# A change to a kernel

A Trainium2 kernel in raw Bass. Each change is traced through the code before it is run; then its result is given, and at the end why.

## The inputs

From the reference program:

~~~python
kernel_name = 'mk_perceiver_d1_seqx_r4_b5f8c8'
~~~

The reference program's inputs, by name, type and shape:

~~~text
x: float32 [64, 32, 256]
ctx_768: float32 [64, 257, 192]
L0_xattn_Wq: float32 [256, 256]
L0_xattn_bq: float32 [256]
L0_xattn_Wk: float32 [192, 256]
L0_xattn_bk: float32 [256]
L0_xattn_Wv: float32 [192, 256]
L0_xattn_bv: float32 [256]
L0_xattn_Wo: float32 [256, 256]
L0_xattn_bo: float32 [256]
L0_attn_W: float32 [256, 256]
L0_attn_proj: float32 [256]
L0_attn_concat_w: float32 [256, 512]
L0_attn_concat_b: float32 [256]
L0_ffn_Wg: float32 [8, 256]
L0_ffn_W1: float32 [8, 1024, 256]
L0_ffn_b1: float32 [8, 1024]
L0_ffn_Wo: float32 [256, 512]
L0_ffn_bo: float32 [256]
~~~

## The kernel

This version passes the check below. Parts that the changes do not touch are left out, as marked.

~~~python
from contextlib import ExitStack
import numpy as np
import concourse.bass as bass
from concourse import mybir
ALU = mybir.AluOpType
ACT = mybir.ActivationFunctionType
AX = mybir.AxisListType
F32 = mybir.dt.float32
F32R = mybir.dt.float32r
F16 = mybir.dt.float16
I32 = mybir.dt.int32
T, NQ, C, CK, NK = 64, 32, 256, 192, 257
NKP = 258
NT = T * NQ
NTILE = NT // 128
# ... lines 16 to 24 left out
C_ID = 0
# ... lines 26 to 56 left out
def build(nc, d, out, vx_d, y_d, g_d):
    ctx = ExitStack()
    with ctx:
        def sem(name):
            return ctx.enter_context(nc.semaphore(name))
        B = [ctx.enter_context(nc.psum_tensor(f"bank{i}", [128, 512], F32)) for i in range(8)]
        top = [0]
        def area(start, end):
            top[0] = [BASE + int(start * KB), BASE + int(end * KB)]
        def put(name, shape, dt=F32):
            size = 2 if dt == F16 else 4
            for n in shape[1:]:
                size *= n
            size = -(-size // 32) * 32
            at, end = top[0]
            assert at + size <= end, (name, at + size - end)
            top[0][0] += size
            return nc.alloc_sbuf_tensor_at(name, shape, dt, offset=at)
        area(0, 27)
        cst = put("cst", [128, C_END])
        xb = put("xb", [128, NTILE, C])
        bcol = put("bcol", [128, 8])
        bcc = put("bcc", [128, 3, C])
# ... lines 80 to 97 left out
        Wo = put("Wo", [128, 2, C])
        WaR = put("WaR", [128, 2, 2, C], F32R)
        WcR = put("WcR", [128, 2, 2, 2 * C], F32R)
        ident = cst[:, C_ID:C_ID + 128]
# ... lines 102 to 167 left out
        wA = put("wA", [128, 2, 2 * C])
        wH = put("wH", [128, 2, 2 * C], F32R)
        wL = put("wL", [128, 2, 2 * C], F32R)
        Wq = put("Wq", [128, 2, C])
        base = put("base", [128, C])
# ... lines 173 to 176 left out
        Mb = put("Mb", [128, 2, C])
# ... lines 178 to 194 left out
        xa = xb
        cf = cst
        gm = cf[:, C_GM:C_GM + 4]
        om = cf[:, C_OM:C_OM + 4]
# ... lines 199 to 205 stand in the diff
            return [WcR[:, w, n - 1, :] for w in range(2)]
        with nc.Block() as block:
            @block.sync
            def _(sp):
# ... lines 210 to 217 left out
                for i, w in enumerate(("Wk", "Wv")):
                    o = i * C
                    sp.dma_start(wA[:, 0, o:o + C], d[w][0:128, :]).then_inc(s_w, 16)
                    sp.dma_start(wA[0:64, 1, o:o + C], d[w][128:192, :]).then_inc(s_w, 16)
                    sp.dma_start(wA[64:128, 1, o:o + C], d[w][128:192, :]).then_inc(s_w, 16)
# ... lines 223 to 235 left out
                sp.dma_start(bcc[:, :, :], bcast(d["brow"], 128)).then_inc(s_w3, 16)
# ... lines 237 to 245 left out
                for w in range(2):
                    sp.dma_start(bass.AP(tensor=vx_d.tensor, offset=w * 4 * T * 260,
# ... lines 248 to 258 left out
                for j in range(2, NPAIR):
# ... lines 260 to 270 left out
                    if j == 22:
                        sp.wait_ge(s_t0, 8)
                        sp.dma_start(xb[0:64, :, :], xbd[0]).then_inc(s_xb, 16)
                        sp.dma_start(xb[64:128, :, :], xbd[1]).then_inc(s_xb, 16)
            @block.gpsimd
            def _(g):
# ... lines 277 to 283 left out
                def rstd(c):
# ... lines 285 to 288 left out
                    g.tensor_tensor(rs[:, k], mv[:, k, 1], epw[:, 0, k], ALU.add).then_inc(s_ep, 1)
# ... lines 290 to 299 left out
                def split(j, n):
# ... lines 301 to 306 left out
                    if n < 2:
                        g.tensor_scalar(hA[:, b, n, :, :], cx[:, b, n, :, :], 1.0, None, ALU.mult).then_inc(s_hi, 1)
# ... lines 309 to 317 left out
                def spread(i):
# ... lines 319 to 322 left out
                    g.tensor_tensor(QH[:, i % 2, :, :].rearrange("p g (h q) -> p g h q", h=4),
                                    qh[:, :, i, :].unsqueeze(2).broadcast_to([128, 4, 4, NQ]),
                                    gm.unsqueeze(1).unsqueeze(3).broadcast_to([128, 4, 4, NQ]), ALU.mult
                                    ).then_inc(s_qb, 1)
                    g.tensor_tensor(QL[:, i % 2, :, :].rearrange("p g (h q) -> p g h q", h=4),
                                    ql[:, :, i, :].unsqueeze(2).broadcast_to([128, 2, 4, NQ]),
                                    gm.unsqueeze(1).unsqueeze(3).broadcast_to([128, 2, 4, NQ]), ALU.mult
# ... lines 330 to 332 left out
                for i in range(T):
# ... lines 334 to 359 left out
                    if 47 <= i < 47 + NTILE:
                        m = i - 47
                        g.tensor_tensor(xb[:, m, :], xb[:, m, :], base[:, :], ALU.add).then_inc(s_xbb, 1)
                        g.wait_ge(s_xbb, m + 1)
            @block.vector
            def _(v):
# ... lines 366 to 372 left out
                def xnorm(c):
                    v.wait_ge(s_mv, 4 * c + 4)
                    v.wait_ge(s_rs, c + 1)
                    for n in range(4 * c, 4 * c + 4):
                        v.tensor_scalar(xa[:, n, :], xa[:, n, :], mv[:, n, 0:1], rs[:, n:n + 1],
                                        ALU.subtract, ALU.mult).then_inc(s_xn, 1)
                def qevac(c):
                    for m in range(2):
# ... lines 381 to 383 left out
                        v.tensor_scalar(qT[:, m, :], pT[m][:, :], bcol[:, m:m + 1], 0.25, ALU.add, ALU.mult
# ... lines 385 to 409 left out
                vs = B[6][0:T, 0:C].rearrange("p (g c) -> p g c", g=4)
# ... lines 411 to 414 left out
                v.tensor_tensor(base[:, :], B[7][:, 0:C], bcc[:, 0, :], ALU.add).then_inc(s_basee, 1)
# ... lines 416 to 421 left out
                def negmax(i, p):
# ... lines 423 to 425 left out
                    v.tensor_scalar(nm[:, i % 2, 2 * p:2 * p + 2], mx[:, i % 2, 2 * p:2 * p + 2], CLAMP, -1.0,
                                    ALU.min, ALU.mult).then_inc(s_nm, 1)
                def klow(i, m):
                    v.wait_ge(s_ke, 4 * i + 2 * m + 2)
                    for gg in range(2):
                        r = slice(64 * gg, 64 * gg + 64)
                        o = slice(64 * (1 - gg), 128 - 64 * gg)
                        v.scalar_tensor_tensor(out=KS[o, i % 2, 2 * m + gg, :], in0=pP[(3 * i + m) % 2][r, 0:NKP],
                                               scalar=bcol[r, 2 + m:3 + m], in1=KS[r, i % 2, 2 * m + gg, :].bitcast(F32),
                                               op0=ALU.add, op1=ALU.subtract).then_inc(s_kl, 1)
# ... lines 436 to 445 left out
                def otsum(i):
                    v.wait_ge(s_ot, i + 1)
                    v.tensor_reduce(OT[:, :, :].rearrange("p m (b t) -> p m b t", t=T)[:, :, :, i],
                                    pO[i % 2][:, 0:C].rearrange("p (m h q) -> p m q h", m=2, h=4), AX.X, ALU.add
# ... lines 450 to 454 left out
                def rmask(i):
                    v.wait_ge(s_rc, i + 1)
                    v.tensor_tensor(rm[:, i % 2, :, :], rc[:, i % 2, :].unsqueeze(2).broadcast_to([128, 4, 4]),
                                    om.unsqueeze(1).broadcast_to([128, 4, 4]), ALU.mult).then_inc(s_rm, 1)
                def norm(i):
                    v.wait_ge(s_rm, i + 1)
                    v.tensor_tensor(Mb[:, i % 2, :].rearrange("p (g h c) -> p g h c", g=4, h=4),
                                    pO[i % 2][:, 0:260].rearrange("p (g c) -> p g c", g=4)[:, :, 0:64]
                                    .rearrange("p g (h c) -> p g h c", h=4),
                                    rm[:, i % 2, :, :].unsqueeze(3).broadcast_to([128, 4, 4, 16]), ALU.mult
# ... lines 465 to 506 left out
            def _(a):
                def qchunk(c):
                    for k in range(2):
# ... lines 510 to 512 left out
                        a.activation(xnT[:, k, :], pT[k][:, :], ACT.Copy).then_inc(s_t0e, 1)
                qchunk(0)
                for j in range(2):
                    a.wait_ge(s_cx[j], 48)
                    for n in range(2):
                        a.activation(hA[:, j, n, :, :], cx[:, j, n, :, :], ACT.Copy).then_inc(s_hi, 1)
# ... lines 519 to 527 left out
                def vevac(i):
# ... lines 529 to 532 left out
                    a.activation(Vs[:, i % 3, :, :, 0:64],
                                 pP[n % 2][:, :].rearrange("p (c g e) -> p c g e", c=2, g=4), ACT.Copy
                                 ).then_inc(s_ve, 1)
                def tevac(i):
# ... lines 537 to 540 left out
                    a.activation(PTt[:, i % 2, :], pP[n % 2][0:96, 384:512], ACT.Copy).then_inc(s_tte, 1)
                def ptevac(i, p):
                    a.wait_ge(s_t, 2 * i + p + 1)
                    a.activation(PT[:, i % 2, p, :, :].rearrange("p a b -> p (a b)"), pT[p][:, :], ACT.Copy
# ... lines 545 to 550 left out
                for i in range(-1, T + 2):
# ... lines 552 to 571 left out
                    if i in (8, 10, 28):
                        n = (8, 10, 28).index(i)
                        a.wait_ge([s_w2, s_w2, s_ws][n], [48, 48, 16][n])
                        a.activation(whalves(n)[0], wA[:, n % 2, :], ACT.Copy).then_inc(s_wsh, 1)
            @block.tensor
            def _(t):
                t.wait_ge(s_c, 48)
                def qturn(c):
                    for k in range(2):
                        if c:
                            t.wait_ge(s_pte[k], 16 * c - 10)
                        for j in range(4 * c, 4 * c + 4):
                            t.wait_ge(s_xn, j + 1)
                            mm = t.transpose(pT[k][:, 128 * (j % 4):128 * (j % 4) + 128], xa[:, j, 128 * k:128 * k + 128],
                                             ident)
# ... lines 587 to 618 left out
                def vproj(i):
                    n = 3 * i + 2
                    wait_pp(n)
                    for c in range(2):
                        for e, (x, w) in enumerate(terms((i // 2) % 2, i % 2)):
                            mm = t.matmul(pP[n % 2][:, C * c:C * c + C], x[:, 128 * c:128 * c + 128], w[:, C:2 * C],
# ... lines 625 to 637 left out
                def transp(i, p):
# ... lines 639 to 647 left out
                    for gg in range(2):
                        for c in range(2):
                            o = 256 * gg + 128 * c
                            mm = t.transpose(pT[p][:, o:o + 128], Pm[:, i % 2, 2 * p + gg, 128 * c:128 * c + 128], ident)
                    mm.then_inc(s_t, 1)
                def tail(i):
# ... lines 654 to 658 left out
                    t.transpose(pP[n % 2][0:96, 384:512], Pt[:, i % 2, :], ident).then_inc(s_tt, 1)
# ... lines 660 to 678 left out
                def gather(i):
                    t.wait_ge(s_m, i + 1)
                    for m in range(2):
                        mm = t.transpose(pO[i % 2][:, 128 * m:128 * m + 128], Mb[:, i % 2, 128 * m:128 * m + 128], ident)
# ... lines 683 to 687 left out
                for k in range(2):
                    K = 128 - 64 * k
                    mm = t.matmul(B[6][0:T, 0:C], c256[0:K, k, :], wA[0:K, k, C:2 * C], start=(k == 0), stop=(k == 1))
                mm.then_inc(s_vx, 1)
                for k in range(2):
                    mm = t.matmul(B[7][:, 0:C], bcol[:, 4 + k:5 + k].broadcast_to([128, 128]), Wo[:, k, :],
# ... lines 694 to 728 left out
        xn = put("xn", [128, 4, C])
        area(155, 207.75)
        stg = put("stg", [128, 3, 1024])
        keep3 = top[0][0]
        XY = put("XY", [128, 2, 4, 512])
# ... lines 734 to 736 left out
        AT = put("AT", [128, 4, 128])
        zs = put("zs", [128, 2, 512])
        yn = put("yn", [128, 4, C])
        gh = put("gh", [128, 2, 512])
        u_y = sem("u_y")
        u_x = sem("u_x")
# ... lines 743 to 746 left out
        u_xn = sem("u_xn")
# ... lines 748 to 760 left out
        u_ate = sem("u_ate")
        u_xy = sem("u_xy")
        u_ye = sem("u_ye")
        u_cb = sem("u_cb")
        u_o = sem("u_o")
        u_z = sem("u_z")
        u_zt = sem("u_zt")
        u_b2 = sem("u_b2")
# ... lines 769 to 772 left out
        f_yn = sem("f_yn")
        f_yd = sem("f_yd")
        f_t = sem("f_t")
        f_hi = sem("f_hi")
        f_g = sem("f_g")
# ... lines 778 to 782 left out
        w_h = sem("w_h")
        w_l = sem("w_l")
# ... lines 785 to 787 left out
        m10 = cst[:, C_M01 + 1:C_M01 + 2]
        uses = [(("y", 0, h), u_x, h + 1) for h in range(2)]
        for k in range(7):
            if 0 <= k - 1 < 4:
                uses += [(("h", k - 1, m), u_he, 2 * (k - 1) + m + 1) for m in range(2)]
            if 0 <= k - 2 < 4:
                uses += [(("at", k - 2), u_ate, k - 1)]
# ... lines 795 to 809 stand in the diff
            return B[place[key] % 8]
        def w1(q, part):
            o = (q // 2) * 4096 + part * 2048 + (q % 2) * 1024
            return W1[:, o:o + 1024]
        def load_piece(sp, q):
            if q >= NW:
                sp.wait_ge(w_l, q - NW + 1)
            sp.dma_start(stg[:, q % NW, :], d["W1T"][q // 2, 128 * (q % 2):128 * (q % 2) + 128, :]
                         ).then_inc(w_d[q % NW], 16)
        def highs(a, q):
            a.wait_ge(w_d[q % NW], 16 * (q // NW + 1))
            if q >= 10:
                a.wait_ge(u_y, 8)
            if q >= 12:
                a.wait_ge(u_xy, 16)
                a.wait_ge(u_b2, 16)
            a.activation(w1(q, 0), stg[:, q % NW, :], ACT.Copy).then_inc(w_h, 1)
# ... lines 827 to 847 stand in the diff
            def _(t):
                t.wait_ge(s_ote, T)
                t.wait_ge(s_w2, 48)
                t.wait_ge(s_wsd, 6)
                def take(*key):
                    n = place[key]
                    if n >= 8:
                        _, s, val = uses[n - 8]
                        t.wait_ge(s, val)
                    return B[n % 8]
                def attended(c):
                    for h in range(2):
                        b = take("y", c, h)
                        for jj in range(2):
                            j = 4 * c + 2 * h + jj
                            for m in range(2):
# ... lines 864 to 870 stand in the diff
                        t.wait_ge(u_tl, 2 * c + 2)
                        for m in range(2):
                            b = take("h", c, m)
                            e = 0
# ... lines 875 to 881 left out
                    if 0 <= c < 4:
                        b = take("at", c)
                        t.wait_ge(u_a, 2 * c + 2)
                        for j in range(4):
                            mm = t.transpose(b[:, 128 * j:128 * j + 128], Ab[:, c % 2, j, :], ident)
                        mm.then_inc(u_at, 1)
                    c = k - 1
                    if 0 <= c < 4:
                        b = take("s", c)
# ... lines 891 to 896 left out
                    if 0 <= c < 4:
                        for j in range(4):
                            b = take("xy", c, j)
                            e = 0
                            for h in range(2):
                                s = slice(128 * j, 128 * j + 128)
                                for x, w in ((xTh, 0), (xTh, 1), (xTl, 0)):
# ... lines 904 to 928 stand in the diff
                        t.wait_ge(f_hi, 2 * c + 2)
                        for j in range(4):
                            for h in range(2):
                                mm = t.matmul(b[:, E * j:E * j + E], gh[:, h, 128 * j:128 * j + 128], WgT[:, h, :],
                                              start=(h == 0), stop=(h == 1))
                        mm.then_inc(f_g, 1)
                    if k < 4:
                        for h in range(2):
                            b = take("t", k, h)
                            for j in range(4):
# ... lines 939 to 945 stand in the diff
                cnt = [0]
                def link(ins):
                    cnt[0] += 1
                    ins.then_inc(u_ch, 1)
# ... lines 950 to 952 left out
                def gate(c):
                    k = slice(4 * c, 4 * c + 4)
                    v.wait_ge(f_g, c + 1)
                    v.tensor_copy(gl[:, k, :], bank("g", c)[:, 0:4 * E].rearrange("p (n e) -> p n e", e=E)
                                  ).then_inc(f_gl, 1)
                    v.wait_ge(f_gl, c + 1)
                    link(v.tensor_reduce(gs[:, 0, k], gl[:, k, :], AX.X, ALU.max))
                    v.tensor_tensor(gl[:, k, :], gl[:, k, :], bc(gs[:, 0, k]), ALU.subtract).then_inc(f_gs, 1)
                def choose(c):
                    k = slice(4 * c, 4 * c + 4)
                    v.wait_ge(f_ge, c + 1)
                    link(v.tensor_reduce(gs[:, 1, k], gl[:, k, :], AX.X, ALU.add))
                    link(v.reciprocal(gs[:, 2, k], gs[:, 1, k]))
                    link(v.tensor_tensor(gl[:, k, :], gl[:, k, :], bc(gs[:, 2, k]), ALU.mult))
                    for j in range(4 * c, 4 * c + 4):
                        v.max(g8[:, j, :], gl[:, j, :]).then_inc(f_gt, 1)
                    for j in range(4 * c, 4 * c + 4):
                        v.wait_ge(f_gt, 8 * c + j - 4 * c + 1)
                        v.max_index(gi[:, j, :], g8[:, j, :], gl[:, j, :]).then_inc(f_gt, 1)
                    v.wait_ge(f_gt, 8 * c + 8)
                    link(v.tensor_copy(gs[:, 0:2, k], gi[:, k, 0:2].rearrange("p n a -> p a n")))
                    iot = cst[:, C_IOTA:C_IOTA + 8].unsqueeze(1).broadcast_to([128, 4, E])
                    v.tensor_tensor(oh[:, 0, k, :], iot, bc(gs[:, 0, k]), ALU.is_equal)
                    link(v.tensor_tensor(oh[:, 1, k, :], iot, bc(gs[:, 1, k]), ALU.is_equal))
                    link(v.tensor_tensor(Mk[:, k, :], oh[:, 0, k, :], oh[:, 1, k, :], ALU.add))
                    for j in range(4 * c, 4 * c + 4):
                        link(v.tensor_tensor(cum[:, j + 1, :], cum[:, j, :], Mk[:, j, :], ALU.add))
                    link(v.tensor_tensor(gs[:, 2, k], g8[:, k, 0], g8[:, k, 1], ALU.add))
                    link(v.tensor_scalar(gs[:, 2, k], gs[:, 2, k], 1e-9, None, ALU.add))
                    link(v.reciprocal(gs[:, 3, k], gs[:, 2, k]))
                    link(v.tensor_tensor(cmb[:, :, k], g8[:, k, 0:2].rearrange("p n a -> p a n"),
                                         gs[:, 3, k].unsqueeze(1).broadcast_to([128, 2, 4]), ALU.mult))
# ... lines 985 to 987 left out
                def first(k):
                    for h in range(2):
# ... lines 990 to 992 left out
                        v.tensor_tensor(xb[:, j:j + 2, :], bank("y", k, h)[:, :].rearrange("p (a c) -> p a c", a=2),
                                        xb[:, j:j + 2, :], ALU.add).then_inc(u_x, 1)
                    for j in range(4):
                        v.wait_ge(u_x, 2 * k + j // 2 + 1)
                        v.bn_stats(st[:, 4 * k + j, :], xb[:, 4 * k + j, :]).then_inc(u_st, 1)
# ... lines 998 to 1001 left out
                for k in range(7):
                    if k < 4:
                        v.wait_ge(u_rs, k + 1)
                        if k:
                            v.wait_ge(u_t, 2 * k)
                            v.wait_ge(u_b2, 4 * k)
                        for j in range(4):
# ... lines 1009 to 1019 stand in the diff
                        if c:
                            v.wait_ge(u_a, 2 * c)
                        for h in range(2):
                            r = slice(64 * h, 64 * h + 64)
                            v.tensor_tensor(L[r, :, :],
                                            bank("s", c)[r, :].rearrange("p (j h s) -> p j h s", h=2, s=64)[:, :, h, :],
                                            cst[r, C_MN:C_MN + 64].unsqueeze(1).broadcast_to([64, 4, 64]), ALU.add
# ... lines 1027 to 1031 left out
                    if 0 <= c < 4:
                        v.wait_ge(u_ex, c + 1)
                        link(v.tensor_reduce(sm[:, 1, :], L[:, :, :], AX.X, ALU.add))
                        link(v.reciprocal(sm[:, 2, :], sm[:, 1, :]))
                        v.wait_ge(u_az, 1)
                        for h in range(2):
                            r = slice(64 * h, 64 * h + 64)
                            v.tensor_tensor(Ab[r, c % 2, :, 64 * h:64 * h + 64], L[r, :, :],
                                            sm[r, 2, :].unsqueeze(2).broadcast_to([64, 4, 64]), ALU.mult
                                            ).then_inc(u_a, 1)
                    c = k - 2
                    if 0 <= c < 4:
                        for h in range(2):
                            v.wait_ge(u_o, 2 * c + h + 1)
# ... lines 1046 to 1048 left out
                            v.tensor_tensor(zs[:, h, :].rearrange("p (a c) -> p a c", a=2),
                                            bank("ay", c, h)[:, :].rearrange("p (a c) -> p a c", a=2),
                                            XY[:, c % 2, 2 * h:2 * h + 2, 0:C], ALU.add).then_inc(u_z, 1)
                    c = k - 2
                    if 0 <= c < 4:
                        for h in range(2):
                            v.wait_ge(u_zt, 2 * c + h + 1)
                            v.wait_ge(u_b2, 4 * c + 4)
                            j = 4 * c + 2 * h
                            v.scalar_tensor_tensor(out=xb[:, j:j + 2, :],
                                                   in0=zs[:, h, :].rearrange("p (a c) -> p a c", a=2), scalar=m01,
                                                   in1=xb[:, j:j + 2, :], op0=ALU.mult, op1=ALU.add).then_inc(u_x3, 1)
                        for j in range(4 * c, 4 * c + 4):
                            v.wait_ge(u_x3, j // 2 + 1)
                            v.bn_stats(st[:, j, :], xb[:, j, :]).then_inc(f_st, 1)
# ... lines 1064 to 1076 stand in the diff
                        v.wait_ge(f_rs, c + 1)
                        if c:
                            v.wait_ge(f_t, 2 * c)
                            v.wait_ge(f_yd, 16 * c)
                        for j in range(4):
# ... lines 1082 to 1088 stand in the diff
                g.wait_ge(s_ote, T)
                g.memset(Ab[:, :, :, :], 0.0).then_inc(u_az, 1)
                cnt = [0]
                def rstd(c, ready, done):
                    k = slice(4 * c, 4 * c + 4)
                    g.wait_ge(ready, 4 * c + 4)
                    g.tensor_tensor(rs[:, k], mv[:, k, 1], epw[:, 0, k], ALU.add).then_inc(u_e, 1)
# ... lines 1096 to 1099 left out
                for k in range(7):
                    if 0 <= k - 1 < 4:
                        c = k - 1
                        for j in range(4):
# ... lines 1104 to 1119 stand in the diff
                        for m in range(2):
                            a.wait_ge(u_h, 2 * c + m + 1)
                            if c:
                                a.wait_ge(u_sc, c)
                            a.activation(hp[:, m, :], bank("h", c, m)[:, :], ACT.Tanh).then_inc(u_he, 1)
                    c = k - 2
                    if 0 <= c < 4:
                        a.wait_ge(u_at, c + 1)
                        if c:
                            a.wait_ge(u_o, 2 * c)
                        a.activation(AT[:, :, :].rearrange("p j n -> p (j n)"), bank("at", c)[:, :], ACT.Copy
                                     ).then_inc(u_ate, 1)
                    c = k - 1
                    if 0 <= c < 4:
                        for j in range(4):
                            a.wait_ge(u_xy, 4 * c + j + 1)
                            if c >= 2:
                                a.wait_ge(u_z, 2 * (c - 1))
                            a.activation(XY[:, c % 2, j, :], bank("xy", c, j)[:, :], ACT.Copy).then_inc(u_ye, 1)
# ... lines 1139 to 1178 stand in the diff
        th = put("th", [128, E, 16])
# ... lines 1180 to 1185 stand in the diff
        area(22.375, 23.875)
        rq = put("rq", [128, 2, 2, NTILE], I32)
        rf = put("rf", [128, 2, 2, NTILE])
        ew = put("ew", [1, 2, 40], I32)
        i16 = put("i16", [128, 128], F16)
        area(26.3125, 27)
        ti = put("ti", [128, E])
        tj = put("tj", [128, 3, E])
# ... lines 1194 to 1199 stand in the diff
        zT = put("zT", [128, 2, 512])
        fo = put("fo", [128, 4, C])
        r_b = sem("r_b")
        r_p = sem("r_p")
# ... lines 1204 to 1208 left out
        r_i = sem("r_i")
# ... lines 1210 to 1229 left out
        def choice_rows(k):
            return B16[:, NTILE * k:NTILE * k + NTILE, :]
        def tb(i):
            return B[2 + i % 2]
        def ab(i):
            return [(B[4], B[5]), (B[6], B[7]), (B[0], B[1])][i % 3]
        with nc.Block() as block:
            @block.sync
            def _(sp):
# ... lines 1239 to 1245 stand in the diff
                    sp.dma_start(g_d[128 * i:128 * i + 128, :], gg[:, i % 2, :]).then_inc(e_gd[i % 2], 16)
                od = out.rearrange("t (n b) c -> n b t c", b=2)
                for j in range(NTILE):
                    sp.wait_ge(c_f, j + 1)
                    sp.dma_start(od[j], fo[:, j % 4, :]).then_inc(c_out[j % 4], 16)
                for s in c_out:
# ... lines 1252 to 1258 stand in the diff
                    g.wait_ge(r_B0, k + 1)
# ... lines 1260 to 1265 stand in the diff
                    if i >= 3:
                        g.wait_ge(e_t, i - 2)
                    g.indirect_dma_start(out=Xg[:, i % 3, :], out_offset=None, in_=y_d,
                                         in_offset=bass.IndirectOffsetOnAxis(ap=inv[:, i:i + 1], axis=0)
# ... lines 1270 to 1273 left out
                for j in range(NTILE):
                    if j >= 4:
                        g.wait_ge(c_z, j - 3)
                    for k in range(2):
                        g.indirect_dma_start(out=cg[:, j % 4, k, :], out_offset=None, in_=g_d,
                                             in_offset=bass.IndirectOffsetOnAxis(ap=pi[:, k, j:j + 1], axis=0)
                                             ).then_inc(c_g[j % 4], 16)
            def glu(v, i):
# ... lines 1282 to 1288 left out
                v.tensor_tensor(sg[:, i % 2, :], ab(i)[1][:, :], bf[:, bass.DynSlice(w + 512, 512)], ALU.add
# ... lines 1290 to 1293 left out
                v.tensor_tensor(gg[:, i % 2, :], ab(i)[0][:, :], bf[:, bass.DynSlice(w, 512)], ALU.add
# ... lines 1295 to 1297 left out
                v.tensor_tensor(gg[:, i % 2, :], gg[:, i % 2, :], sg[:, i % 2, :], ALU.mult).then_inc(e_g, 1)
            def final(v, j):
# ... lines 1300 to 1302 left out
                v.tensor_tensor(fo[:, j % 4, :], B[4 + j % 4][:, 0:C], xb[:, j, :], ALU.add).then_inc(c_f, 1)
            @block.vector
            def _(v):
# ... lines 1306 to 1316 left out
                link(v.tensor_reduce(ti[:, :], th[:, :, :], AX.X, ALU.add))
                link(v.tensor_copy(tj[:, 0, :], ti[:, :]))
                a, b = 0, 1
                for s in (1, 2, 4):
                    v.tensor_copy(tj[:, b, 0:s], tj[:, a, 0:s]).then_inc(r_c, 1)
                    cnt[0] += 1
                    link(v.tensor_tensor(tj[:, b, s:E], tj[:, a, s:E], tj[:, a, 0:E - s], ALU.add))
# ... lines 1324 to 1326 left out
                link(v.tensor_scalar(tj[:, 2, :], tj[:, 2, :], 128.0, None, ALU.mult))
                link(v.tensor_tensor(ps[:, :, :], B[0][:, 0:128].rearrange("p (n e) -> p n e", e=E),
                                     tj[:, 2, :].unsqueeze(1).broadcast_to([128, NTILE, E]), ALU.add))
                for k in range(2):
                    link(v.tensor_tensor(oh[:, k, :, :], oh[:, k, :, :], ps[:, :, :], ALU.mult))
                    link(v.tensor_reduce(pf[:, k, :], oh[:, k, :, :], AX.X, ALU.add))
                link(v.tensor_copy(pi[:, :, :], pf[:, :, :]))
                v.tensor_scalar(rq[:, 0, :, :], pi[:, :, :], 127, None, ALU.bitwise_and).then_inc(r_c, 1)
                cnt[0] += 1
# ... lines 1336 to 1342 stand in the diff
                                    ).then_inc(r_B0, 1)
                for n in range(32):
                    k, j = n // NTILE, n % NTILE
                    if n >= 4:
                        v.wait_ge(r_i, n - 3)
                    v.tensor_scalar(A16[:, n % 4, :], i16[:, :], rf[:, 0, k, j:j + 1], None, ALU.is_equal
                                    ).then_inc(r_A, 1)
                link(v.tensor_tensor(te[:, :, :], cst[:, C_I128:C_I128 + 40].unsqueeze(2).broadcast_to([128, 40, E]),
                                     incl.unsqueeze(1).broadcast_to([128, 40, E]), ALU.is_ge))
                link(v.tensor_reduce(tf[:, :], te[:, :, :], AX.X, ALU.add))
# ... lines 1353 to 1359 stand in the diff
                for i in range(NS):
                    v.wait_ge(e_hi, i + 1)
                    v.tensor_tensor(xl[:, i % 2, :, :].rearrange("p k n -> p (k n)"), tb(i)[:, 0:C],
                                    xh[:, i % 2, :, :].rearrange("p k n -> p (k n)").bitcast(F32), ALU.subtract
# ... lines 1364 to 1366 left out
                    if i >= 2 and i - 2 < NTILE:
                        n = i - 2
                        v.scalar_tensor_tensor(out=xb[:, n, :], in0=bcc[:, 2, :], scalar=gs[:, 0, n:n + 1],
                                               in1=xb[:, n, :], op0=ALU.mult, op1=ALU.add).then_inc(r_b3, 1)
                glu(v, NS - 1)
                v.wait_ge(r_b3, NTILE)
                for j in range(NTILE):
# ... lines 1374 to 1376 left out
                    v.tensor_scalar(zc[:, j % 2, :], cg[:, j % 4, 0, :], cmb[:, 0, j:j + 1], None, ALU.mult
                                    ).then_inc(c_m, 1)
                    v.wait_ge(c_m, j + 1)
                    v.scalar_tensor_tensor(out=zc[:, j % 2, :], in0=cg[:, j % 4, 1, :], scalar=cmb[:, 1, j:j + 1],
                                           in1=zc[:, j % 2, :], op0=ALU.mult, op1=ALU.add).then_inc(c_z, 1)
# ... lines 1382 to 1386 left out
            def _(a):
                def high(i):
                    a.wait_ge(e_t, i + 1)
                    if i >= 2:
# ... lines 1391 to 1397 stand in the diff
                    if i + 1 < NS:
                        high(i + 1)
                    a.wait_ge(e_ad, 2 * i + 1)
                    a.activation(sg[:, i % 2, :], sg[:, i % 2, :], ACT.Sigmoid).then_inc(e_sg, 1)
                for j in range(NTILE):
# ... lines 1403 to 1405 left out
                    a.activation(zT[:, j % 2, :], B[j % 2][:, :], ACT.Copy).then_inc(c_te, 1)
            @block.tensor
            def _(t):
# ... lines 1409 to 1415 left out
                for n in range(32):
                    t.wait_ge(r_A, n + 1)
                    t.wait_ge(r_B1, n // NTILE + 1)
                    t.matmul(B[1][:, 0:40], A16[:, n % 4, :], B16[:, n, :], start=(n == 0), stop=(n == 31)
                             ).then_inc(r_i, 1)
                t.wait_ge(r_ew, 2)
                t.wait_ge(w_l, 16)
                t.wait_ge(r_iv, 1)
                def turn(i):
# ... lines 1425 to 1427 left out
                    for k in range(2):
                        mm = t.transpose(tb(i)[:, 128 * k:128 * k + 128], Xg[:, i % 3, 128 * k:128 * k + 128], ident)
                    mm.then_inc(e_t, 1)
                turn(0)
                for i in range(NS):
# ... lines 1433 to 1438 left out
                    for h in (1, 0):
                        o = ab(i)[h][:, :]
                        for k in range(2):
                            for x, part in ((xh, 0), (xh, 1), (xl, 0)):
                                mm = t.matmul(o, x[:, i % 2, k, :],
                                              W1[:, bass.DynSlice(w + (part * 2048 + k * 1024 + 512 * h), 512)],
# ... lines 1445 to 1447 left out
                def back(j):
# ... lines 1449 to 1451 left out
                    for m in range(4):
                        mm = t.transpose(B[j % 2][:, 128 * m:128 * m + 128], zc[:, j % 2, 128 * m:128 * m + 128], ident)
# ... lines 1454 to 1457 left out
                for j in range(NTILE):
                    if j + 1 < NTILE:
                        back(j + 1)
                    t.wait_ge(c_te, j + 1)
                    if j >= 4:
                        t.wait_ge(c_f, j - 3)
                    for m in range(4):
# ... lines 1465 to 1473 stand in the diff
    from concourse.bass_utils import run_bass_kernel_spmd
    nc = bacc.Bacc("TRN2", target_bir_lowering=False, num_devices=1)
    a = {k: np.asarray(v) for k, v in inputs.items()}
    ctx = a["ctx_768"]
# ... lines 1478 to 1499 left out
    out = nc.dram_tensor("out", [T, NQ, C], F32, kind="ExternalOutput").ap()
    vx_d = nc.dram_tensor("vx_d", [2, 4, T, 260], F32, kind="Internal").ap()
    y_d = nc.dram_tensor("y_d", [NT, C], F32, kind="Internal").ap()
# ... lines 1503 to 1506 left out
~~~

## The check

Each version is built for the chip and then run in the instruction-level simulator with its race detector on. The run must end, and the outputs must be finite and agree with the reference within bounds. A version can fail by a data race, a semaphore race, a deadlock, NaN or inf, wrong values, a read of memory that it has not written, or a refusal by the build. The simulator fills memory that was never written with NaN and refuses most reads of bytes that still belong to an earlier tile.

## Change 1, to the kernel above

~~~diff
--- before.py
+++ after.py
@@ -199,7 +199,6 @@
         pP = [B[2], B[3]]
         pT = [B[4], B[5]]
         pO = [B[6], B[7]]
-        NST = 16
         def whalves(n):
             if n == 0:
                 return [WaR[:, w, :, :].rearrange("p k n -> p (k n)") for w in range(2)]
@@ -795,15 +794,16 @@
             if 0 <= k - 1 < 4:
                 uses += [(("s", k - 1), u_l, 2 * (k - 1) + 2)]
                 uses += [(("xy", k - 1, j), u_ye, 4 * (k - 1) + j + 1) for j in range(4)]
-            if 0 <= k - 3 < 4:
-                uses += [(("t3", k - 3, h), f_hi, 2 * (k - 3) + h + 1) for h in range(2)]
-            if 0 <= k - 2 < 4:
-                uses += [(("ay", k - 2, h), u_z, 2 * (k - 2) + h + 1) for h in range(2)]
+            turned = [(("t3", k - 3, h), f_hi, 2 * (k - 3) + h + 1) for h in range(2) if 0 <= k - 3 < 4]
+            summed = [(("ay", k - 2, h), u_z, 2 * (k - 2) + h + 1) for h in range(2) if 0 <= k - 2 < 4]
+            uses += summed + turned if k == 5 else turned + summed
             if 0 <= k - 3 < 4:
                 uses += [(("g", k - 3), f_gl, k - 2)]
+            if k == 0:
+                uses += [(("y", 1, h), u_x, h + 3) for h in range(2)]
             if k < 4:
                 uses += [(("t", k, h), u_tl, 2 * k + h + 1) for h in range(2)]
-            if k + 1 < 4:
+            if 1 <= k < 3:
                 uses += [(("y", k + 1, h), u_x, 2 * k + h + 3) for h in range(2)]
         place = {u[0]: n for n, u in enumerate(uses)}
         def bank(*key):
@@ -827,21 +827,22 @@
         def lows(g, q):
             g.wait_ge(w_h, q + 1)
             g.tensor_tensor(w1(q, 1), stg[:, q % NW, :], w1(q, 0).bitcast(F32), ALU.subtract).then_inc(w_l, 1)
-        PIECES = [[0, 1, 2], [3, 4], [5, 6], [7, 8], [9, 10], [11, 12], [13], [14, 15]]
+        PIECES = [[0, 1, 2], [3, 4], [5, 6], [7, 8], [9], [10], [11, 12]]
+        LATE = [13, 14, 15]
         NW = 3
         with nc.Block() as block:
             @block.sync
             def _(sp):
                 sp.wait_ge(s_ote, T)
                 for k in range(7):
-                    for q in PIECES[k]:
+                    for q in PIECES[k] if k < 4 else range(9, 13) if k == 4 else []:
                         load_piece(sp, q)
                     c = k - 2
                     if 0 <= c < 4:
                         sp.wait_ge(f_yn, 4 * c + 4)
                         sp.dma_start(y_d.rearrange("(n p) c -> p n c", p=128)[:, 4 * c:4 * c + 4, :], yn[:, :, :]
                                      ).then_inc(f_yd, 16)
-                for q in PIECES[7]:
+                for q in LATE:
                     load_piece(sp, q)
                 sp.wait_ge(f_yd, 64)
             @block.tensor
@@ -864,7 +865,29 @@
                                 mm = t.matmul(b[:, C * jj:C * jj + C], OT[:, m, 128 * j:128 * j + 128], Wo[:, m, :],
                                               start=(m == 0), stop=(m == 1))
                         mm.then_inc(u_y, 1)
+                def turned(k):
+                    c = k - 3
+                    if 0 <= c < 4:
+                        for h in range(2):
+                            b = take("t3", c, h)
+                            for j in range(4):
+                                t.wait_ge(f_yn, 4 * c + j + 1)
+                                mm = t.transpose(b[:, 128 * j:128 * j + 128], yn[:, j, 128 * h:128 * h + 128], ident)
+                            mm.then_inc(f_t, 1)
+                def summed(k):
+                    c = k - 2
+                    if 0 <= c < 4:
+                        t.wait_ge(u_ate, c + 1)
+                        t.wait_ge(u_ye, 4 * c + 4)
+                        for h in range(2):
+                            b = take("ay", c, h)
+                            for jj in range(2):
+                                j = 2 * h + jj
+                                mm = t.matmul(b[:, C * jj:C * jj + C], AT[:, j, :], XY[:, c % 2, j, C:2 * C],
+                                              start=True, stop=True)
+                            mm.then_inc(u_o, 1)
                 attended(0)
+                attended(1)
                 for k in range(7):
                     c = k - 1
                     if 0 <= c < 4:
@@ -904,25 +927,8 @@
                                     mm = t.matmul(b[:, :], x[:, h, s], WcR[:, w, h, :], start=(e == 0), stop=(e == 5))
                                     e += 1
                             mm.then_inc(u_xy, 1)
-                    c = k - 3
-                    if 0 <= c < 4:
-                        for h in range(2):
-                            b = take("t3", c, h)
-                            for j in range(4):
-                                t.wait_ge(f_yn, 4 * c + j + 1)
-                                mm = t.transpose(b[:, 128 * j:128 * j + 128], yn[:, j, 128 * h:128 * h + 128], ident)
-                            mm.then_inc(f_t, 1)
-                    c = k - 2
-                    if 0 <= c < 4:
-                        t.wait_ge(u_ate, c + 1)
-                        t.wait_ge(u_ye, 4 * c + 4)
-                        for h in range(2):
-                            b = take("ay", c, h)
-                            for jj in range(2):
-                                j = 2 * h + jj
-                                mm = t.matmul(b[:, C * jj:C * jj + C], AT[:, j, :], XY[:, c % 2, j, C:2 * C],
-                                              start=True, stop=True)
-                            mm.then_inc(u_o, 1)
+                    for step in ((summed, turned) if k == 5 else (turned, summed)):
+                        step(k)
                     c = k - 3
                     if 0 <= c < 4:
                         b = take("g", c)
@@ -939,7 +945,7 @@
                                 t.wait_ge(u_xn, 4 * k + j + 1)
                                 mm = t.transpose(b[:, 128 * j:128 * j + 128], xn[:, j, 128 * h:128 * h + 128], ident)
                             mm.then_inc(u_t, 1)
-                    if k + 1 < 4:
+                    if 1 <= k < 3:
                         attended(k + 1)
             @block.vector
             def _(v):
@@ -1009,11 +1015,6 @@
                             n = 4 * k + j
                             v.tensor_scalar(xn[:, j, :], xb[:, n, :], mv[:, n, 0:1], rs[:, n:n + 1],
                                             ALU.subtract, ALU.mult).then_inc(u_xn, 1)
-                        for j in range(4):
-                            n = 4 * k + j
-                            v.wait_ge(u_xn, n + 1)
-                            v.scalar_tensor_tensor(out=xb[:, n, :], in0=xn[:, j, :], scalar=m10, in1=xb[:, n, :],
-                                                   op0=ALU.mult, op1=ALU.add).then_inc(u_b2, 1)
                     c = k - 1
                     if 0 <= c < 4:
                         v.wait_ge(u_sc, c + 1)
@@ -1064,13 +1065,19 @@
                         for j in range(4 * c, 4 * c + 4):
                             v.wait_ge(f_st, j + 1)
                             v.bn_aggr(mv[:, j, :], st[:, j, :]).then_inc(f_mv, 1)
-                    if 0 <= k - 3 < 4:
+                    if k in (3, 4, 6):
                         gate(k - 3)
                     if k < 4:
                         for h in range(2):
                             v.wait_ge(u_te, 2 * k + h + 1)
                             v.tensor_tensor(xTl[:, h, :], bank("t", k, h)[:, :], xTh[:, h, :].bitcast(F32), ALU.subtract
                                             ).then_inc(u_tl, 1)
+                    if k < 4:
+                        for j in range(4):
+                            n = 4 * k + j
+                            v.wait_ge(u_xn, n + 1)
+                            v.scalar_tensor_tensor(out=xb[:, n, :], in0=xn[:, j, :], scalar=m10, in1=xb[:, n, :],
+                                                   op0=ALU.mult, op1=ALU.add).then_inc(u_b2, 1)
                     if k + 1 < 4:
                         first(k + 1)
                     if 0 <= c < 4:
@@ -1082,7 +1089,10 @@
                             n = 4 * c + j
                             v.tensor_scalar(yn[:, j, :], xb[:, n, :], mv[:, n, 0:1], rs[:, n:n + 1],
                                             ALU.subtract, ALU.mult).then_inc(f_yn, 1)
-                    if 0 <= k - 3 < 4:
+                    if k == 5:
+                        gate(2)
+                        choose(1)
+                    if k in (3, 5, 6):
                         choose(k - 3)
             @block.gpsimd
             def _(g):
@@ -1104,16 +1114,31 @@
                             g.wait_ge(u_ye, 4 * c + j + 1)
                             g.tensor_tensor(XY[:, c % 2, j, 0:C], XY[:, c % 2, j, 0:C], bcc[:, 1, :], ALU.add
                                             ).then_inc(u_cb, 1)
-                    lows(g, PIECES[k][0])
+                    if k < 5:
+                        lows(g, PIECES[k][0])
                     if 0 <= k - 2 < 4:
                         rstd(k - 2, f_mv, f_rs)
                     if k + 1 < 4:
                         rstd(k + 1, u_mv, u_rs)
-                    for q in PIECES[k][1:]:
+                    for q in PIECES[k][1:] if k < 5 else PIECES[k]:
                         lows(g, q)
             @block.scalar
             def _(a):
                 a.wait_ge(s_ote, T)
+                def turned(k):
+                    c = k - 3
+                    if 0 <= c < 4:
+                        for h in range(2):
+                            a.wait_ge(f_t, 2 * c + h + 1)
+                            if c:
+                                a.wait_ge(f_g, c)
+                            a.activation(gh[:, h, :], bank("t3", c, h)[:, :], ACT.Copy).then_inc(f_hi, 1)
+                def squashed(k):
+                    c = k - 2
+                    if 0 <= c < 4:
+                        for h in range(2):
+                            a.wait_ge(u_z, 2 * c + h + 1)
+                            a.activation(zs[:, h, :], zs[:, h, :], ACT.Tanh).then_inc(u_zt, 1)
                 for k in range(7):
                     c = k - 1
                     if 0 <= c < 4:
@@ -1139,40 +1164,33 @@
                             if j == 0:
                                 a.wait_ge(u_sub, c + 1)
                                 a.activation(L[:, :, :], L[:, :, :], ACT.Exp).then_inc(u_ex, 1)
-                    c = k - 3
-                    if 0 <= c < 4:
-                        for h in range(2):
-                            a.wait_ge(f_t, 2 * c + h + 1)
-                            if c:
-                                a.wait_ge(f_g, c)
-                            a.activation(gh[:, h, :], bank("t3", c, h)[:, :], ACT.Copy).then_inc(f_hi, 1)
-                    highs(a, PIECES[k][0])
-                    c = k - 2
-                    if 0 <= c < 4:
-                        for h in range(2):
-                            a.wait_ge(u_z, 2 * c + h + 1)
-                            a.activation(zs[:, h, :], zs[:, h, :], ACT.Tanh).then_inc(u_zt, 1)
+                    if k != 5:
+                        turned(k)
+                        if k < 5:
+                            highs(a, PIECES[k][0])
+                    squashed(k)
+                    if k == 5:
+                        highs(a, 10)
+                        turned(k)
+                    if k == 6:
+                        highs(a, 11)
+                        highs(a, 12)
                     if k < 4:
                         for h in range(2):
                             a.wait_ge(u_t, 2 * k + h + 1)
                             if k:
                                 a.wait_ge(u_xy, 4 * k)
                             a.activation(xTh[:, h, :], bank("t", k, h)[:, :], ACT.Copy).then_inc(u_te, 1)
-                    c = k - 3
-                    if 0 <= c < 4:
+                    for c in {3: [0], 5: [1, 2], 6: [3]}.get(k, []):
                         a.wait_ge(f_gs, c + 1)
                         a.activation(gl[:, 4 * c:4 * c + 4, :], gl[:, 4 * c:4 * c + 4, :], ACT.Exp).then_inc(f_ge, 1)
-                    for q in PIECES[k][1:]:
+                    for q in PIECES[k][1:] if k < 5 else []:
                         highs(a, q)
         area(155, 167)
         Xg = put("Xg", [128, 3, C])
         xh = put("xh", [128, 2, 2, 128], F32R)
         xl = put("xl", [128, 2, 2, 128], F32R)
-        woT_at = top[0][0]
         WoT = put("WoT", [128, 4, C])
-        inv = put("inv", [128, 40], I32)
-        top[0][0] = woT_at
-        B16 = put("B16", [128, 32, 40], F16)
         area(167, 207.75)
         bb = put("bb", [128, E, 1024])
         keep4 = top[0][0]
@@ -1180,6 +1198,7 @@
         ps = put("ps", [128, NTILE, E])
         te = put("te", [128, 40, E])
         A16 = put("A16", [128, 4, 128], F16)
+        B16 = put("B16", [128, 32, 40], F16)
         top[0][0] = keep4
         sg = put("sg", [128, 2, 512])
         gg = put("gg", [128, 2, 512])
@@ -1194,6 +1213,7 @@
         pf = put("pf", [128, 2, NTILE])
         pi = put("pi", [128, 2, NTILE], I32)
         tf = put("tf", [128, 40])
+        inv = put("inv", [128, 40], I32)
         area(27, 60)
         cg = put("cg", [128, 4, 2, 512])
         zc = put("zc", [128, 2, 512])
@@ -1239,7 +1259,6 @@
                 for e in range(E):
                     sp.dma_start(bb[:, e, :], bcast(d["b1"][e], 128)).then_inc(w_b[e // 2], 16)
                 sp.wait_ge(w_l, 16)
-                sp.wait_ge(r_i, 32)
                 sp.dma_start(WoT[:, :, :], d["fWoT"].rearrange("(k p) n -> p k n", p=128)).then_inc(w_o, 16)
                 for i in range(NS):
                     sp.wait_ge(e_g, i + 1)
@@ -1252,7 +1271,7 @@
                     sp.wait_ge(s, 64)
             @block.gpsimd
             def _(g):
-                for q in PIECES[7]:
+                for q in LATE[:2]:
                     lows(g, q)
                 g.wait_ge(r_f, 1)
                 for k in range(2):
@@ -1260,6 +1279,8 @@
                     g.tensor_tensor(choice_rows(k), choice_rows(k),
                                     cst[:, C_TOK:C_TOK + NTILE].unsqueeze(2).broadcast_to([128, NTILE, 40]), ALU.mult
                                     ).then_inc(r_B1, 1)
+                lows(g, LATE[2])
+                g.wait_ge(w_l, 16)
                 g.wait_ge(r_iv, 1)
                 g.wait_ge(f_yd, 64)
                 for i in range(NS):
@@ -1336,7 +1357,6 @@
                 link(v.tensor_scalar(rq[:, 1, :, :], pi[:, :, :], 7, None, ALU.logical_shift_right))
                 v.tensor_copy(rf[:, :, :, :], rq[:, :, :, :]).then_inc(r_f, 1)
                 v.wait_ge(r_f, 1)
-                v.wait_ge(w_l, 16)
                 for k in range(2):
                     v.tensor_tensor(choice_rows(k), i16[:, 0:40].unsqueeze(1).broadcast_to([128, NTILE, 40]),
                                     rf[:, 1, k, :].unsqueeze(2).broadcast_to([128, NTILE, 40]), ALU.is_equal
@@ -1353,7 +1373,6 @@
                 link(v.tensor_scalar(tf[:, :], tf[:, :], float(E - 1), None, ALU.min))
                 v.tensor_scalar(ew[:, 0, :], tf[0:1, :], 4096.0, None, ALU.mult).then_inc(r_ew, 1)
                 v.tensor_scalar(ew[:, 1, :], tf[0:1, :], 1024.0, None, ALU.mult).then_inc(r_ew, 1)
-                v.wait_ge(w_l, 16)
                 v.wait_ge(r_i, 32)
                 v.tensor_copy(inv[:, :], B[1][:, 0:40]).then_inc(r_iv, 1)
                 link(v.tensor_tensor(gs[:, 0, :], cmb[:, 0, :], cmb[:, 1, :], ALU.add))
@@ -1391,7 +1410,7 @@
                         a.wait_ge(e_h, 2 * (i - 1))
                     a.activation(xh[:, i % 2, :, :].rearrange("p k n -> p (k n)"), tb(i)[:, 0:C], ACT.Copy
                                  ).then_inc(e_hi, 1)
-                for q in PIECES[7]:
+                for q in LATE:
                     highs(a, q)
                 high(0)
                 for i in range(NS):
@@ -1465,9 +1484,7 @@
                         mm = t.matmul(B[4 + j % 4][:, 0:C], zT[:, j % 2, 128 * m:128 * m + 128], WoT[:, m, :],
                                       start=(m == 0), stop=(m == 3))
                     mm.then_inc(c_o, 1)
-def bcast(ap, n, row=False):
-    if row:
-        return bass.AP(tensor=ap.tensor, offset=ap.offset, ap=[[0, n]] + list(ap.ap[1:]))
+def bcast(ap, n):
     return bass.AP(tensor=ap.tensor, offset=ap.offset, ap=[[0, n]] + list(ap.ap))
 def kernel(**inputs):
     import concourse.bacc as bacc
~~~

### Trace

1. Hunks in order.
- `NST` is deleted.
- The `uses` list reorders `t3`/`ay` at k=5 and lists `("y",1,h)` before `t` of k=0.
- `PIECES` becomes seven lists plus `LATE`, and sp loads 9 to 12 at k=4.
- Tensor gets `turned`, `summed` and an early `attended(1)`.
- Vector moves the `u_b2` loop behind `u_tl`, and regroups `gate` and `choose`.
- Gpsimd regroups `lows`; scalar regroups `highs`, `turned`, `squashed` and the gate Exp.
- `B16` moves behind `A16`, and `inv` behind `tf`.
- Waits dropped: sp `r_i` 32, and vector `w_l` 16 twice. Wait added: gpsimd `w_l` 16 after `lows(g, LATE[2])`.
- `bcast` loses `row`.

2. Does `uses` match the order of `take`? For k=0 the list is y0 (0,1), y1 (2,3), t0 (4,5). Tensor runs `attended(0)`, `attended(1)`, then t0. For k=1: h0 6,7; s0 8; xy0 9-12; t1 13,14; y2 15,16. For k=2: h1 17,18; at0 19; s1 20; xy1 21-24; ay0 25,26; t2 27,28; y3 29,30. Tensor's blocks come in that order, and `if 1 <= k < 3` stands on both sides. At k=5: at3 59, ay3 60,61, t3 of chunk 2 62,63, g2 64, the same as `(summed, turned) if k == 5`. At k=6: 65,66,67. The orders agree.

3. Do the new release waits form a cycle? xy(0,1) at n=10 now waits for n=2, `u_x` 3, from `first(1)` at the end of vector's k=0. That trip needs t0, `u_te` and `u_y` up to 4, all issued before tensor's k=1. xy1 at 23,24 waits `u_x` 5,6 (`first(2)`, vector k=1), and xy2 at 37,38 waits 7,8 (vector k=2). s1 at 20 waits `u_ye` 4; t2 at 28 waits `u_l` 4, and vector makes L of chunk 1 before it needs t2. No cycle is found here.

4. Middle trip k=4. s3 (49) waits `u_z` 3, and xy3 (50-53) waits `u_z` 4, `f_gl` 1, `u_tl` 7 and 8, all from vector's k=3. Vector's `gate(0)` there needs `f_g` 1, which needs tensor's turned(3), summed(3) and g0. ay1 at 42 waits `u_l` 6, which vector gives before `gate(0)`. This advances.

5. Trip k=5. Tensor: at3, then ay3 after `u_ate` 4 and `u_ye` 16, then turned on `f_yn` 12 from vector's k=4. Take 62 waits `f_hi` 3 from scalar's k=4, and g2 at 64 waits `u_z` 5. Scalar: at3 evacuation, `squashed` on `u_z` 7,8, `highs(a, 10)`, `turned` on `f_t` 5,6 and `f_g` 2, then Exp of 1 and 2 on `f_gs` 2 and 3. Vector: z of chunk 3, `u_x3`, bn, yn after `f_rs` 4, `f_t` 6 and `f_yd` 48, then `gate(2)` on `f_g` 3 and `choose(1)`, `choose(2)` on `f_ge` 2 and 3. None of these waits points forward. Scalar's order is swapped too. At k=6, 65 waits `u_z` 6, 66 waits `f_gl` 2 and 67 waits `u_ate` 4, all given.

6. Can sp's four loads at k=4 stall the y store? Load 12 waits `w_l` 10, so `lows(9)`, which needs `highs(9)` on scalar at k=4. That comes after `turned(4)`, whose `f_t` 4 needs `f_yn` 8 from vector's k=3. Gpsimd before `lows(9)` needs `u_ye` 16 and so `u_z` 4. Neither needs the store of chunk 2. Vector at k=4 needs `f_yd` 32, stored at sp's k=2 and 3. The store at sp's k=4 then supplies 48. Load 13 waits `w_l` 11, and `lows(10)` runs at gpsimd's k=5 after `rstd(3)`.

7. Order of highs and lows: scalar gives 9, 10, 11, 12, 13, 14, 15; gpsimd gives 9, 10, 11, 12, 13, 14, then 15 after the two `r_B1`. `w_h` q+1 therefore counts the right piece. `highs(12)` keeps `u_xy` 16 and `u_b2` 16.

8. The moved `u_b2` loop: is `xn` overwritten before it is read? The next trip's `xn` waits `u_b2` 4k and `u_t` 2k. The update of chunk c into `xb` waits `u_b2` 4c+4. `first(k + 1)` works on other rows of `xb`. The tensor engine only reads `xn` alongside, so nothing is lost.

9. `gate(2)` before `choose(1)`: `gs` and `gl` are sliced by chunk, `f_gl` and `f_gs` still rise 0,1,2,3, and `f_gt` waits count 8c in the order of `choose`. The last line of `link`'s body is left out, but its count follows program order.

10. `inv` space: area(26.3125, 27) is 704 bytes. `ti` 32, `tj` 96, `pf` 128, `pi` 128, `tf` 160, `inv` 160 sum to 704, and the assertion is `<=`. It fits exactly. Whether an earlier buffer had the last 160 bytes is in left-out lines.

11. `B16` space: after `bb` (32768 bytes) 8960 remain. `th` 512, `ps` 512, `te` 1280, `A16` 1024, `B16` 2560 make 5888. The other area now holds 3072+2048+2048+4096 = 11264 of 12288.

12. Who else has B16's bytes, 3328 to 5888 past `keep4`? `sg` slot 1 and `gg` slot 0, written by `glu` on vector. Vector still passes `v.wait_ge(r_i, 32)` first, and that covers the last matmul read of `B16`. From the earlier phase `gh` and perhaps `yn` lie below those bytes, in the same stretch. `gh` is last read by the g matmuls of chunk 3, which vector has awaited through `f_g` 4; these also follow the `yn` transposes. sp waits for the y store's reads of `yn` with `sp.wait_ge(f_yd, 64)` at the end of its section, if the bytes meet at all; `A16` and `te` sit below `B16` in the same stretch.

13. Do the dropped `w_l` waits leave `stg` open? `Xg`, `xh`, `xl`, `WoT` lie over it. `WoT` follows `sp.wait_ge(w_l, 16)`; the dropped `r_i` guarded only the old `B16` alias. The gather follows `g.wait_ge(w_l, 16)`, which also covers the scalar reads through `w_h` 16. `xh` follows `e_t`, and `xl` follows `e_hi`. The tensor engine keeps its own `w_l` wait before reading `W1`.

14. Does `lows(15)` behind `r_f` deadlock? Vector reaches `r_f` with no `w_l` wait now, `r_B0` follows, and scalar's `highs(15)` needs only load 15, behind `w_l` 13. Load 15 issues after `lows(12)`. The chain is open.

15. `bcast(d["brow"], 128)` and the `b1` call do not use `row`; other calls are unseen. The comprehensions put the `if` inside, and the local `turned` functions do not disturb the list already used for `place`.

16. Weighing: no printed line gives a fault. The riskiest new access is the gather into `Xg` over `stg` once vector's wait is gone, closed by `g.wait_ge(w_l, 16)`; next come `B16` and `inv` in their new places, resting partly on unseen lines. The forecast is that the version passes.

Verdict before the run: it passes the check (chance of passing: 84 in 100).

### Result

The version passed the check.

## Why change 1 passed

A near version failed with a data race:

~~~text
RaceCondition: Single-core race (core 0)
WRITE(Xg_11429) without proper synchronization with prior op READ(stg_10072) which is Pool instruction #409, but this WRITE is only synchronized with Pool instructions through #406. The current op is SDMA packets on SWDGE queue 0 (qPoolDynamic) engines 0,1,2,3,4,5,6,7,8,9,10,11,12,13,14,15 (#0 on engine 0).
Prior Instruction I-11606 :  PL TensorTensor wait:S[w_h]>=16 out=[dt.float32r@W1_66_set+31744:[[32768, 128], [1, 1024]]] in=[dt.float32@stg_10072_set:[[3072, 128], [1, 1024]], dt.float32@W1_66_set+29696:[[32768, 128], [1, 1024]]] op=AluOpType.subtract  update:S[w_l]++1
[cut]
~~~

From that version to this one (the hunks that bear on the fault; 8 others are left out):

~~~diff
--- before.py
+++ after.py
@@ -829,6 +828,6 @@
             g.wait_ge(w_h, q + 1)
             g.tensor_tensor(w1(q, 1), stg[:, q % NW, :], w1(q, 0).bitcast(F32), ALU.subtract).then_inc(w_l, 1)
-        PIECES = [[0, 1, 2], [3, 4], [5, 6], [7, 8], [9], [], []]
-        LATE = [10, 11, 12, 13, 14, 15]
+        PIECES = [[0, 1, 2], [3, 4], [5, 6], [7, 8], [9], [10], [11, 12]]
+        LATE = [13, 14, 15]
         NW = 3
         with nc.Block() as block:
@@ -1271,5 +1272,5 @@
             @block.gpsimd
             def _(g):
-                for q in LATE[:3]:
+                for q in LATE[:2]:
                     lows(g, q)
                 g.wait_ge(r_f, 1)
@@ -1279,6 +1280,6 @@
                                     cst[:, C_TOK:C_TOK + NTILE].unsqueeze(2).broadcast_to([128, NTILE, 40]), ALU.mult
                                     ).then_inc(r_B1, 1)
-                for q in LATE[3:]:
-                    lows(g, q)
+                lows(g, LATE[2])
+                g.wait_ge(w_l, 16)
                 g.wait_ge(r_iv, 1)
                 g.wait_ge(f_yd, 64)
~~~

The easiest break is the first gather. `Xg` starts at 155 KB and fills 3072 bytes, all inside slot 0 of `stg` (4096 bytes). Pieces 12 and 15 use that slot (`q % NW` is 0). With both `v.wait_ge(w_l, 16)` lines gone, `r_iv` and `r_i` reach back on Pool only to the second `r_B1`. `lows(g, LATE[2])`, piece 15, comes after that. `g.wait_ge(w_l, 16)` makes gpsimd wait for all sixteen subtractions before `indirect_dma_start` writes `Xg`.

The near version ran `for q in LATE[3:]: lows(g, q)`, pieces 13 to 15, and had no such wait. The message names the unordered read: Pool instruction #409, a subtract with `S[w_h]>=16`, so `lows(15)`. Pool is synchronized only through #406, likely the second `r_B1`, with 407 to 409 being pieces 13 to 15. The WRITE to `Xg_11429` is an SWDGE gather.

The rule comes from the message and from the Trainium skill's GPSIMD page: completion gates whatever waits on the instruction's semaphore and does not hold back the next Pool instruction, so a gather later in Pool's program is not by itself ordered behind the compute reads. The near version's harm on a chip is not run.

The trace in hindsight. The forecast was right. Step 13 decided it: it ties the gather to `g.wait_ge(w_l, 16)`, and step 16 ranks that access first, where the near version raced. A false statement: step 14, "`highs(15)` needs only load 15". It also waits `u_y` 8, `u_xy` 16 and `u_b2` 16, and stands behind `highs(13)` and `highs(14)` on scalar; `highs(12)` has already met those three waits, so the chain stays open. The places (67 the last), 704, 8960, 5888 and 11264 recount correctly. Step 12 rested on left-out lines for the buffers under `B16`, and step 10 left open whether `inv`'s bytes had an earlier owner. The pass settles those, and step 15's unseen `bcast` calls, for the simulator only.

To carry over. When a wait on a compute semaphore is removed or Pool compute is moved behind the chain that releases a Pool-issued gather, check that the gather's destination does not alias bytes which that compute still reads, unless Pool itself waits on the semaphore of that compute or of later Pool compute, or on work that another engine issued behind such a wait, or makes an explicit drain.
